# A change to a kernel

A Trainium2 kernel in raw Bass. Each change is traced through the code before it is run; then its result is given, and at the end why.

## The inputs

From the reference program:

~~~python
kernel_name = 'mk_gps_d1_gnn_r8_305a37'
~~~

The reference program's inputs, by name, type and shape:

~~~text
x: float32 [12500, 256]
src: int32 [200000]
dst: int32 [200000]
L0_gnn_weight: float32 [256, 256]
L0_gnn_attn_l: float32 [4, 64]
L0_gnn_attn_r: float32 [4, 64]
L0_mix_Wq: float32 [256, 256]
L0_mix_Wk: float32 [256, 256]
L0_mix_Wv: float32 [256, 256]
L0_mix_Wm: float32 [256, 256]
L0_mix_W1: float32 [512, 512]
L0_mix_W2: float32 [512, 256]
L0_mix_g1: float32 [256]
L0_mix_b1: float32 [256]
L0_mix_g2: float32 [256]
L0_mix_b2: float32 [256]
L0_ffn_sW1: float32 [256, 256]
L0_ffn_sb1: float32 [256]
L0_ffn_sW2: float32 [256, 128]
L0_ffn_sb2: float32 [128]
L0_ffn_sW3: float32 [128, 256]
L0_ffn_sb3: float32 [256]
L0_ffn_eW1: float32 [4, 256, 128]
L0_ffn_eb1: float32 [4, 128]
L0_ffn_eW2: float32 [4, 128, 64]
L0_ffn_eb2: float32 [4, 64]
L0_ffn_eW3: float32 [4, 64, 256]
L0_ffn_eb3: float32 [4, 256]
L0_ffn_gW: float32 [256, 4]
L0_ffn_gb: float32 [4]
~~~

## The kernel

This version passes the check below. Parts that the changes do not touch are left out, as marked.

~~~python
from contextlib import ExitStack
import concourse.bass as bass
from concourse import mybir
F32 = mybir.dt.float32
F32R = mybir.dt.float32r
I32 = mybir.dt.int32
ALU = mybir.AluOpType
ACT = mybir.ActivationFunctionType
AXX = mybir.AxisListType.X
N_NODES = 12500
C = 256
HEADS, HEAD_CH = 4, 64
MIX_HEADS, MIX_CH = 8, 32
EXPERTS, TOPK = 4, 2
LN_EPS, ATT_EPS = 1e-5, 1e-6
P = 128
R = 125
T = 4
GR = R * T
NG = N_NODES // GR
CK = C // P
BANK = 512
XT_W = C + HEADS
XA_W = XT_W + HEADS
KX_W = C + 2
W_AT, W_TOTAL = {}, 0
# ... lines 27 to 30 left out
def gps_layer(nc, A):
    ctx = ExitStack()
    with ctx:
        def sb(name, shape, dt=F32, stack=ctx):
            return stack.enter_context(nc.sbuf_tensor(name, shape, dt))
        sems = {}
        def sem(name):
            if name not in sems:
                sems[name] = ctx.enter_context(nc.semaphore("s_" + name))
            return sems[name]
        def need(eng, name, count):
            if not (isinstance(count, int) and count <= 0):
                eng.wait_ge(sem(name), count)
# ... lines 44 to 51 left out
        ident = sb("ident", [P, P])
        w_hi = sb("w_hi", [P, W_TOTAL], F32R)
        w_lo = sb("w_lo", [P, W_TOTAL], F32R)
        gate_w = sb("gate_w", [P, CK, P], F32R)
        out_bias = sb("out_bias", [P, C], F32R)
# ... lines 57 to 63 stand in the diff
        b2_bc = sb("b2_bc", [R, C])
        h_bias = sb("h_bias", [P, 4])
# ... lines 66 to 68 left out
        e2_bias = sb("e2_bias", [P, 2])
        gate_bias = sb("gate_bias", [P, 1])
# ... lines 71 to 77 stand in the diff
        mv = [sb(f"mv_{n}", [R, T, 2]) for n in "xmyzv"]
        rs = [sb(f"rs_{n}", [R, T]) for n in "xmyzv"]
        nm = [sb(f"nm_{n}", [R, T]) for n in "xmyzv"]
# ... lines 81 to 96 stand in the diff
        b1_col = sb("b1_col", [P, CK], stack=ctx1)
        gw_raw = sb("gw_raw", [P, CK, EXPERTS], stack=ctx1)
        ob_raw = sb("ob_raw", [P, C], stack=ctx1)
        ob_hi = sb("ob_hi", [P, C], F32R, stack=ctx1)
        w2_nmean = sb("w2_nmean", [P, 4], stack=ctx1)
        head_mask = sb("head_mask", [P, P], stack=ctx1)
        xn1 = [sb(f"xn1_{n}", [R, T, C], stack=ctx1) for n in range(2)]
# ... lines 104 to 109 left out
        k_lo = [sb(f"k_lo{n}", [R, T, C], F32R, stack=ctx1) for n in range(2)]
        xts = [sb(f"xts{n}", [R, T, XA_W], stack=ctx1) for n in range(2)]
        kx = sb("kx", [P, CK, KX_W], stack=ctx1)
# ... lines 113 to 128 stand in the diff
        h_lo = sb("h_lo", [P, 4, GR], F32R)
        z_hi = sb("z_hi", [P, CK, GR], F32R)
        z_lo = sb("z_lo", [P, CK, GR], F32R)
        s1_hi = sb("s1_hi", [P, 2, GR], F32R)
        s1_lo = sb("s1_lo", [P, 2, GR], F32R)
        e1_hi = sb("e1_hi", [P, 4, GR], F32R)
        e1_lo = sb("e1_lo", [P, 4, GR], F32R)
        s2_hi = sb("s2_hi", [P, GR], F32R)
# ... lines 137 to 143 stand in the diff
        soft_s = sb("soft_s", [R, 2, T])
        cmpb = sb("cmpb", [R, T, EXPERTS, 2, EXPERTS])
        rank = sb("rank", [R, T, EXPERTS])
# ... lines 147 to 153 stand in the diff
            return psum[:, b, 0:GR] if n is None else psum[:, b:b + n, 0:GR]
        def rowt(b, j, w=C):
            return psum[0:R, b + j // 2, (j % 2) * C:(j % 2) * C + w]
        def rows4(b):
            return psum[0:R, b:b + 2, :].rearrange("p b (j n) -> p (b j) n", j=2)
        def wslice(t, name, chunk, lo=0, n=None):
            at, cols = W_AT[name]
            at += chunk * cols + lo
            return t[:, at:at + (cols if n is None else n)]
        def split_mm(pe, out, w, x, first, last):
            (wh, wl), (xh, xl) = w, x
            pe.matmul(out, wh, xh, start=first, stop=False)
            pe.matmul(out, wh, xl, start=False, stop=False)
            return pe.matmul(out, wl, xh, start=False, stop=last)
        block = ctx.enter_context(nc.Block())
        def steps(eng, step, first, last):
            turns = (last - first) // 2
            with eng.Fori(first, first + 2 * turns, 2) as i:
                step(i, first % 2)
                step(i + 1, (first + 1) % 2)
            for i in range(first + 2 * turns, last):
                step(i, i % 2)
        def dma16(v, par):
            return 16 * (v // 2 + 1) if isinstance(v, int) else 8 * (v - par) + 16
        def load_idx(sp, v, par):
            sp.dma_start(idx[par][:, 0, :], src_rows[v]).then_inc(sem(f"idx{par}"), 16)
            sp.dma_start(idx[par][:, 1, :], dst_rows[v]).then_inc(sem(f"idx{par}"), 16)
        def wr(name, chunks):
            at, cols = W_AT[name]
# ... lines 183 to 211 left out
        for at in (0, 32, 64):
# ... lines 213 to 221 left out
        def _(sp):
            def load_x(v, par, prefix):
                sp.dma_start(xb[par][:], x_rows[v]).then_inc(sem(f"{prefix}{par}"), 16)
            load_x(0, 0, "x")
# ... lines 226 to 253 stand in the diff
                    load_idx(sp, i + 2, par)
                if c:
                    need(sp, "out", i - 1)
                    sp.dma_start(out_rows[i - 2], xmid[par][:]).then_inc(sem(f"st{par}"), 16)
                if a and more:
                    need(sp, "t", i + 1)
                    load_x(i + 2, par, "y")
# ... lines 261 to 268 left out
        def _(pe):
            def transposes(src, b, done):
                for c in range(CK):
                    for j in range(T):
                        last = pe.transpose(psum[:, b + c, j * R:(j + 1) * R], src[:, j, c * P:(c + 1) * P],
                                            ident[0:R, 0:R])
                last.then_inc(sem(done), 1)
# ... lines 276 to 297 left out
            def p1_kx(v, par, pair, first=False, last=False):
# ... lines 299 to 307 left out
                if pair == 1:
                    end.then_inc(sem("kx"), 1)
            def phase1(v, par, kx=True, more=True):
                p1_k(v, par)
                if more:
                    p1_transpose(v + 1, 1 - par)
                for pair in range(2):
# ... lines 315 to 320 stand in the diff
            phase1(0, 0, kx=False)
            phase1(1, 1)
            steps(pe, phase1, 2, NG - 1)
# ... lines 324 to 327 left out
            for o in range(4):
                for c in range(CK):
# ... lines 330 to 346 stand in the diff
            last.then_inc(sem("p1_pe"), 1)
            def w1_part(half, o, b, x):
                for c in range(CK):
                    k = 2 * half + c
# ... lines 351 to 362 stand in the diff
                if c:
                    need(pe, *(("s1_relu", 2 * (i - 1)), ("e1_relu", 4 * (i - 2) + 1))[pair])
                for j in (2 * pair, 2 * pair + 1):
                    for k in range(4):
# ... lines 367 to 373 stand in the diff
                    need(pe, "y", i - 1)
                    transposes(row_n, 0, "mt")
                    w1_part(0, 2, 6, xT)
# ... lines 377 to 383 left out
                        need(pe, "y", i - 1)
                    transposes(row_z, 0, "zt")
# ... lines 386 to 395 stand in the diff
                        need(pe, "h_relu", 4 * (i - 1) + 1)
                    else:
# ... lines 398 to 404 left out
                    hidden("sW1", 0, 0, 5, zT).then_inc(sem("s1_mm"), 1)
                    hidden("sW1", 0, 1, 0, zT).then_inc(sem("s1_mm"), 1)
                    need(pe, "lts", i - 1)
# ... lines 408 to 420 stand in the diff
                    for e in range(EXPERTS):
                        if e == 3:
                            need(pe, "l_read", i - 1)
                        hidden("eW1", 2 * e, 0, 1 + e, zT).then_inc(sem("e1_mm"), 1)
                if a:
                    need(pe, "q", i + 1)
                    for j in range(T):
                        for q in range(CK):
                            last = pe.matmul(psum[0:R, 6, j * MIX_HEADS:(j + 1) * MIX_HEADS], tile(qf, q, j),
                                             ksum_h[:, q, :], start=q == 0, stop=q == CK - 1)
                    last.then_inc(sem("den"), 1)
# ... lines 432 to 453 stand in the diff
                    for q in range(2):
                        need(pe, "e1_lo", 2 * (i - 2) + q + 1)
                        for m in range(2):
                            e = 2 * q + m
# ... lines 458 to 467 stand in the diff
                    for j in range(T):
                        for q in range(CK):
                            last = split_mm(pe, rowt(6, j), (tile(z_hi, q, j), tile(z_lo, q, j)),
# ... lines 471 to 478 left out
                    w1_part(0, 1, 5, xT)
                if c:
                    need(pe, "s2_lo", i - 1)
# ... lines 482 to 488 stand in the diff
                            need(pe, "e2_lo", i - 1)
                        for q in range(2):
                            last = split_mm(pe, out, (tile(h_hi, q, j), tile(h_lo, q, j)),
# ... lines 492 to 498 stand in the diff
            phase2(NG, NG % 2, a=False)
            phase2(NG + 1, (NG + 1) % 2, a=False, b=False)
        @block.scalar
        def _(act):
            def normalize(out, src, which, done):
                for j in range(T):
                    last = act.activation(out[:, j, :], src(j), ACT.Identity,
                                          bias=nm[which][:, j:j + 1], scale=rs[which][:, j:j + 1])
                last.then_inc(sem(done), 1)
# ... lines 508 to 512 left out
            def p1_copyT(v, par):
                need(act, "x1t", v + 1)
                need(act, "xt_mm", 2 * (v - 1))
                act.activation(x1T_hi[par][:], colT(0, 2), ACT.Copy).then_inc(sem("x1T_hi"), 1)
            def phase1(v, par, more=2):
                need(act, "k_mm", v + 1)
                need(act, "k_split", v)
                act.activation(kf[:], rows4(2), ACT.Exp).then_inc(sem("k_exp"), 1)
                if more >= 1:
                    p1_copyT(v + 1, 1 - par)
                for pair in range(2):
                    need(act, "xt_mm", 2 * v + pair + 1)
                    if pair == 0:
                        need(act, f"tab{par}", 2 * dma16(v - 2, par))
                    act.activation(xts[par][:, 2 * pair:2 * pair + 2, :], psum[0:R, 4:6, 0:XA_W],
                                   ACT.Copy).then_inc(sem("xts"), 1)
                if more >= 2:
                    p1_norm(v + 2, par)
# ... lines 531 to 537 left out
            for v in range(NG - 3, NG):
# ... lines 539 to 544 left out
                if v == NG - 1:
                    for c in range(CK):
                        act.activation(wslice(w_hi, "W1", 2 + c), wslice(w_raw, "W1", 2 + c), ACT.Identity,
# ... lines 548 to 555 stand in the diff
            def relu_split(out, hi, b, bias, count, mm, done):
                need(act, mm, count)
                act.activation(out, colT(b), ACT.Relu, bias=bias)
# ... lines 559 to 565 stand in the diff
                if c:
# ... lines 567 to 577 stand in the diff
                    if b:
                        relu_split(relu[0][:, o, :], h_hi[:, o, :], 4 + o, h_bias[:, o:o + 1],
                                   4 * (i - 1) + o + 1, "h_mm", "h_relu")
                    if c and o == 0:
                        need(act, "zt", i - 1)
                        act.activation(z_hi[:], colT(0, 2), ACT.Copy).then_inc(sem("z_hi"), 1)
                if b:
                    need(act, "e1_lo", 2 * (i - 2))
# ... lines 586 to 594 stand in the diff
                    need(act, "s2_lo", i - 2)
                    for o in range(2):
                        relu_split(relu[2][:, o, :], s1_hi[:, o, :], 5 if o == 0 else 0, s1_bias[:, o:o + 1],
# ... lines 598 to 601 left out
                if a:
                    need(act, "q_mm", i + 1)
                    need(act, "qz", i)
                    act.activation(qf[:], colT(6, 2), ACT.Exp).then_inc(sem("q_exp"), 1)
                if c:
                    for e in range(EXPERTS):
                        if e == 0:
                            need(act, *(("h_lo", 2 * (i - 1) + 1) if b else ("e2_lo", i - 2)))
                        if e == 2:
                            need(act, *(("h_lo", 2 * (i - 1) + 2) if b else ("e1_lo", 2 * (i - 2))))
                        relu_split(relu[e // 2][:, e % 2, :], e1_hi[:, e, :], 1 + e, e1_bias[:, e:e + 1],
                                   4 * (i - 2) + e + 1, "e1_mm", "e1_relu")
# ... lines 614 to 625 stand in the diff
                if c:
                    need(act, "s1_lo", i - 1)
                    relu_split(relu[2][:, 0, :], s2_hi[:], 4, s2_bias[:, 0:1], i - 1, "s2_mm", "s2_relu")
# ... lines 629 to 634 left out
                    act.activation(h_hi[:, 0:2, :], relu[0][:], ACT.Copy).then_inc(sem("e2_hi"), 1)
                if a:
                    need(act, "rs_m", i + 1)
# ... lines 638 to 644 stand in the diff
            phase2(NG, NG % 2, a=False)
            phase2(NG + 1, (NG + 1) % 2, a=False, b=False)
        @block.vector
        def _(dve):
            tt, ts, stt = dve.tensor_tensor, dve.tensor_scalar, dve.scalar_tensor_tensor
            def stats(which, tiles, src):
                for j in tiles:
                    dve.bn_stats(bn[which % 4][:, j, :], src(j))
            def aggregate(which, done):
                dve.drain()
                for j in range(T):
                    last = dve.bn_aggr(mv[which][:, j, :], bn[which % 4][:, j, :])
                last.then_inc(sem(done), 1)
# ... lines 658 to 677 left out
            tt(wx_lo[:], wx_raw[:], wx_hi[:], ALU.subtract).then_inc(sem("w_split1"), 1)
            p1_stats(1, 1)
            def p1_lowT(v, par):
                need(dve, "x1T_hi", v + 1)
                tt(x1T_lo[par][:], colT(0, 2), x1T_hi[par][:], ALU.subtract).then_inc(sem("x1T"), 1)
            def phase1(v, par, more=2):
                if more >= 2:
                    p1_stats(v + 2, par)
                need(dve, "kx", v - 1)
                need(dve, "xn1", v + 1)
                if isinstance(v, int) and v < 2:
                    need(dve, "xr_ones", 1)
                dve.tensor_copy(xr_hi[par][:, :, 0:C], xn1[par][:]).then_inc(sem("xr_hi"), 1)
                need(dve, "k_exp", v + 1)
                ts(kf[:], kf[:], 1.0, None, ALU.min)
                if more >= 1:
                    p1_lowT(v + 1, 1 - par)
                dve.drain()
                stt(kf[:], rows4(2), 1.0, kf[:], ALU.add, ALU.max).then_inc(sem("kf"), 1)
                dve.drain()
                dve.tensor_copy(k_hi[par][:], kf[:]).then_inc(sem("k_hi"), 1)
# ... lines 699 to 703 left out
            def small_constants():
# ... lines 705 to 710 left out
                for e in range(EXPERTS):
                    tt(gate_sel[:, e // 2, e % 2 * HEAD_CH:(e % 2 + 1) * HEAD_CH],
                       ident[:, e:e + 1].broadcast_to([P, HEAD_CH]),
                       ident[:, 32 + e:33 + e].broadcast_to([P, HEAD_CH]), ALU.add)
# ... lines 715 to 722 stand in the diff
                    dve.tensor_copy(out_bias[at:at + EXPERTS + 1, :], ob_raw[at:at + EXPERTS + 1, :])
                dve.tensor_copy(ob_hi[64:64 + EXPERTS + 1, :], ob_raw[64:64 + EXPERTS + 1, :])
                dve.reduce_sum(w2_nmean[:], w2, AXX)
                dve.drain()
                ts(w2_nmean[:], w2_nmean[:], -1.0 / C, None, ALU.mult).then_inc(sem("w2_mean"), 1)
                tt(gate_w[:, :, EXPERTS:2 * EXPERTS], gw_raw[:], gate_w[:, :, 0:EXPERTS], ALU.subtract)
                tt(out_bias[64:64 + EXPERTS + 1, :], ob_raw[64:64 + EXPERTS + 1, :], ob_hi[64:64 + EXPERTS + 1, :],
                   ALU.subtract)
# ... lines 731 to 737 stand in the diff
                            wslice(w_hi, "W2", k), ALU.add, ALU.subtract)
                if n == 2:
# ... lines 740 to 746 stand in the diff
                else:
# ... lines 748 to 753 stand in the diff
            per = MIX_HEADS // CK
            for q in range(CK):
# ... lines 756 to 762 stand in the diff
            tt(g_lo[:], psum[:, 5, :].rearrange("p (q n) -> p q n", q=CK), g_hi[:],
               ALU.subtract).then_inc(sem("g_split"), 1)
            dve.nop().then_inc(sem("p1_dve"), 1)
            def soft_chain_in(i, par, a, c):
# ... lines 767 to 774 left out
                if c:
                    tt(soft[:, 0, :, :], lt[:, :, 0:EXPERTS], soft[:, 0, :, :], ALU.add).then_inc(sem("l_read"), 1)
# ... lines 777 to 782 left out
                tt(s, s, m.unsqueeze(3).broadcast_to(s.shape), ALU.subtract).then_inc(sem("soft_sub"), 1)
            def soft_views(a, c):
                lo, hi = (0 if c else 1), (2 if a else 1)
# ... lines 786 to 807 left out
                dve.reduce_sum(rank[:], cmpb[:].rearrange("p t e n j -> p t e (n j)"), AXX)
# ... lines 809 to 815 stand in the diff
                dve.drain()
                dve.reciprocal(top_s[:], top_s[:])
                dve.drain()
                tt(top_e[:], top_e[:], top_s[:].unsqueeze(2).broadcast_to([R, T, EXPERTS]), ALU.mult)
                dve.drain()
# ... lines 821 to 828 stand in the diff
                dve.drain()
                dve.reciprocal(rden[:], rden[:])
# ... lines 831 to 843 stand in the diff
                for h in range(HEADS):
                    for j in range(T):
# ... lines 846 to 849 left out
                        else:
                            last = stt(gnn[:, j, :], part, al, gnn[:, j, :], ALU.mult, ALU.add)
# ... lines 852 to 858 stand in the diff
                if b:
                    graph_layer(i - 1, 1 - par)
# ... lines 861 to 869 stand in the diff
                if c:
                    compare(i)
                if a:
# ... lines 873 to 875 left out
                    stt(qf[:], colT(6, 2), 1.0, qf[:], ALU.add, ALU.max).then_inc(sem("q"), 1)
# ... lines 877 to 886 left out
                if a:
                    need(dve, "dx", i + 1)
                    tt(qf[:], qf[:], colT(6, 2), ALU.mult).then_inc(sem("q_den"), 1)
# ... lines 890 to 893 left out
                if a:
                    need(dve, "qz_hi", i + 1)
                    tt(z_lo[:], qf[:], z_hi[:], ALU.subtract).then_inc(sem("qz"), 1)
                if c:
                    need(dve, "e2_relu", 2 * (i - 1))
                    need(dve, "gb", i - 1)
                    tt(relu[0][:], relu[0][:], colT(4, 2), ALU.mult).then_inc(sem("e2g"), 1)
                if b:
                    need(dve, "rs_y", i)
                    need(dve, f"st{1 - par}", dma16(i - 3, 1 - par))
                    for j in range(T):
# ... lines 905 to 919 stand in the diff
                    tt(xmid[1 - par][:], xmid[1 - par][:], base[:], ALU.add).then_inc(sem("xmid"), 1)
# ... lines 921 to 929 left out
                if c:
                    need(dve, "out_mm", i - 1)
# ... lines 932 to 939 stand in the diff
            phase2(NG - 1, (NG - 1) % 2, more=False)
            phase2(NG, NG % 2, a=False)
            phase2(NG + 1, (NG + 1) % 2, a=False, b=False)
        @block.gpsimd
        def _(pool):
            ptt, pts = pool.tensor_tensor, pool.tensor_scalar
            def rstd(which, mvs, count, done, plus_one=None):
# ... lines 947 to 954 left out
                ptt(nm[which][:], nmean[which][:], rs[which][:], ALU.mult).then_inc(sem(done), 1)
# ... lines 956 to 959 left out
            pool.affine_select(out=ident[:], in_=ident[:], compare_op=ALU.not_equal, fill=1.0, base=0,
                               pattern=[[-1, P]], channel_multiplier=1).then_inc(sem("ident"), 1)
# ... lines 962 to 965 left out
            pool.memset(out_bias[:].bitcast(F32), 0.0).then_inc(sem("zeroed"), 1)
# ... lines 967 to 974 left out
            def phase1(v, par, more=True):
                if more:
                    p1_rstd(v + 2, par)
                need(pool, "xr_hi", v + 1)
                need(pool, "kx", v - 1)
                ptt(xr_lo[par][:, :, 0:C], xn1[par][:], xr_hi[par][:, :, 0:C], ALU.subtract).then_inc(sem("x_split"), 1)
                need(pool, "k_hi", v + 1)
                ptt(k_lo[par][:], kf[:], k_hi[par][:], ALU.subtract).then_inc(sem("k_split"), 1)
# ... lines 983 to 1007 stand in the diff
                        idx[par][:, 1, j:j + 1], 0)).then_inc(sem("gath"), 16)
                    pool.indirect_dma_start(ag[par][:, j, :], None, table_al.ap(), bass.IndirectOffsetOnAxis(
                        idx[par][:, 0, j:j + 1], 0)).then_inc(sem("gath"), 16)
            def low(out, src, hi, done):
                ptt(out, src, hi, ALU.subtract).then_inc(sem(done), 1)
            def phase2(i, par, a=True, b=True, c=True, more=True):
                if a:
                    gathers(par)
                if b:
                    for n in range(2):
                        need(pool, "h_relu", 4 * (i - 1) + 2 * n + 2)
                        low(h_lo[:, 2 * n:2 * n + 2, :], relu[n][:], h_hi[:, 2 * n:2 * n + 2, :], "h_lo")
                if c:
                    need(pool, "s1_relu", 2 * (i - 1))
                    low(s1_lo[:], relu[2][:], s1_hi[:], "s1_lo")
                if b:
                    need(pool, "t", i)
                    need(pool, "gnn", i)
                    bv = base[:].rearrange("p j (h d) -> p j h d", h=HEADS)
                    ptt(bv, bv, gnn[:].unsqueeze(2).broadcast_to([R, T, HEADS, HEAD_CH]),
                        ALU.add).then_inc(sem("base"), 1)
                if c:
                    for n in range(2):
                        need(pool, "e1_relu", 4 * (i - 2) + 2 * n + 2)
                        low(e1_lo[:, 2 * n:2 * n + 2, :], relu[n][:], e1_hi[:, 2 * n:2 * n + 2, :], "e1_lo")
                if a and more:
                    rs_of_x(i + 1, 1 - par)
                if b:
                    need(pool, "y", i - 1)
                    rstd(LY, "mv_y", i, "rs_y")
                if c:
                    need(pool, "s2_relu", i - 1)
                    low(s2_lo[:], relu[2][:, 0, :], s2_hi[:], "s2_lo")
                if a:
                    need(pool, "m_norm", i)
                    rstd(LM, "mv_m", i + 1, "rs_m")
                if b:
# ... lines 1045 to 1051 stand in the diff
            steps(pool, phase2, 3, NG - 1)
            phase2(NG - 1, (NG - 1) % 2, more=False)
# ... lines 1054 to 1073 left out
~~~

## The check

Each version is built for the chip and then run in the instruction-level simulator with its race detector on. The run must end, and the outputs must be finite and agree with the reference within bounds. A version can fail by a data race, a semaphore race, a deadlock, NaN or inf, wrong values, a read of memory that it has not written, or a refusal by the build. The simulator fills memory that was never written with NaN and refuses most reads of bytes that still belong to an earlier tile.

## Change 1, to the kernel above

~~~diff
--- before.py
+++ after.py
@@ -57,7 +57,6 @@
         gate_sel = sb("gate_sel", [P, 2, P], F32R)
         ksum_h = sb("ksum_h", [P, CK, MIX_HEADS])
         den_sel = sb("den_sel", [P, CK, P], F32R)
-        den_rows = sb("den_rows", [R, T, P])
         g_hi = sb("g_hi", [P, CK, C], F32R)
         g_lo = sb("g_lo", [P, CK, C], F32R)
         g2_bc = sb("g2_bc", [R, C])
@@ -71,7 +70,7 @@
         beats = sb("beats", [R, EXPERTS, 2, EXPERTS])
         neg_half = sb("neg_half", [R, T])
         eps = sb("eps", [R, T])
-        gate_rows = sb("gate_rows", [R, T, P])
+        scale_rows = sb("scale_rows", [R, T, P])
         rs1 = [sb(f"rs1_{n}", [R, T]) for n in range(2)]
         xb = [sb(f"xb{n}", [R, T, C]) for n in range(2)]
         bn = [sb(f"bn_{n}", [R, T, 6]) for n in "xmyz"]
@@ -81,16 +80,22 @@
         veps = [sb(f"veps_{n}", [R, T]) for n in "xmyzv"]
         nmean = [sb(f"nmean_{n}", [R, T]) for n in "xmyzv"]
         LX, LM, LY, LZ = (0, 4), 1, 2, 3
+        ctx0 = ExitStack()
+        wk_raw = sb("wk_raw", [P, CK, C], stack=ctx0)
+        wx_raw = sb("wx_raw", [P, CK, XA_W], stack=ctx0)
+        attn_bc = sb("attn_bc", [P, 2, C], stack=ctx0)
+        attn_prod = sb("attn_prod", [P, 2, CK, C], stack=ctx0)
+        ctx0.close()
+        row_n = sb("row_n", [R, T, C])
+        xT_hi = sb("xT_hi", [P, CK, GR], F32R)
+        xT_lo = sb("xT_lo", [P, CK, GR], F32R)
+        idx = [sb(f"idx{n}", [R, 2, T], I32) for n in range(2)]
         ctx1 = ExitStack()
         w_raw = sb("w_raw", [P, W_TOTAL], stack=ctx1)
-        wk_raw = sb("wk_raw", [P, CK, C], stack=ctx1)
         wk_hi = sb("wk_hi", [P, CK, C], F32R, stack=ctx1)
         wk_lo = sb("wk_lo", [P, CK, C], F32R, stack=ctx1)
-        wx_raw = sb("wx_raw", [P, CK, XA_W], stack=ctx1)
         wx_hi = sb("wx_hi", [P, CK, XA_W], F32R, stack=ctx1)
         wx_lo = sb("wx_lo", [P, CK, XA_W], F32R, stack=ctx1)
-        attn_bc = sb("attn_bc", [P, 2, C], stack=ctx1)
-        attn_prod = sb("attn_prod", [P, 2, CK, C], stack=ctx1)
         wv = sb("wv", [P, CK, C], stack=ctx1)
         wm = sb("wm", [P, CK, C], stack=ctx1)
         g1_col = sb("g1_col", [P, CK], stack=ctx1)
@@ -113,16 +118,13 @@
         kxT = sb("kxT", [P, CK, C], stack=ctx1)
         kvT = sb("kvT", [P, CK, P], stack=ctx1)
         ctx1.close()
-        row_n = sb("row_n", [R, T, C])
         row_z = sb("row_z", [R, T, C])
         base = sb("base", [R, T, C])
         xmid = [sb(f"xmid{n}", [R, T, C]) for n in range(2)]
-        xT_hi = sb("xT_hi", [P, CK, GR], F32R)
-        xT_lo = sb("xT_lo", [P, CK, GR], F32R)
         qf = sb("qf", [P, CK, GR])
         rden = sb("rden", [R, T, MIX_HEADS])
         rden_hi = sb("rden_hi", [R, T, MIX_HEADS], F32R)
-        rdenT = sb("rdenT", [P, GR], F32R)
+        scaleT = sb("scaleT", [P, GR], F32R)
         mT_hi = sb("mT_hi", [P, CK, GR], F32R)
         mT_lo = sb("mT_lo", [P, CK, GR], F32R)
         h_hi = sb("h_hi", [P, 4, GR], F32R)
@@ -137,7 +139,6 @@
         s2_lo = sb("s2_lo", [P, GR], F32R)
         relu = [sb(f"relu{n}", [P, 2, GR]) for n in range(3)]
         logits = sb("logits", [P, GR])
-        idx = [sb(f"idx{n}", [R, 2, T], I32) for n in range(2)]
         xg = [sb(f"xg{n}", [R, T, XT_W]) for n in range(2)]
         ag = [sb(f"ag{n}", [R, T, HEADS]) for n in range(2)]
         soft = sb("soft", [R, 2, T, 4])
@@ -147,7 +148,6 @@
         top_e = sb("top_e", [R, T, EXPERTS])
         top_s = sb("top_s", [R, T])
         top_hi = sb("top_hi", [R, T, EXPERTS], F32R)
-        gateT = sb("gateT", [P, GR], F32R)
         gnn = sb("gnn", [R, T, HEAD_CH])
         psum = ctx.enter_context(nc.psum_tensor("psum", [P, 8, BANK], F32))
         def colT(b, n=None):
@@ -226,28 +226,29 @@
             for to, of in first_loads:
                 sp.dma_start(to, of).then_inc(sem("w_first"), 16)
             load_x(1, 1, "x")
+            need(sp, "xn1", 1)
+            load_x(2, 0, "x")
             need(sp, "zeroed", 1)
             for to, of in later_loads:
                 sp.dma_start(to, of, allow_slow_non_contiguous=True).then_inc(sem("w_later"), 16)
-            def phase1(v, par, more=True):
-                if more:
-                    need(sp, "xn1", v + 1)
-                    load_x(v + 2, par, "x")
+            def phase1(v, par):
+                if not isinstance(v, int) or v + 3 < NG:
+                    need(sp, "xn1", v + 2)
+                    load_x(v + 3, 1 - par, "x")
+                elif v + 2 <= NG:
+                    need(sp, "xn1", v + 2)
+                    load_x((v + 3) % 2, (v + 3) % 2, "y")
+                    load_idx(sp, (v + 3) % 2, (v + 3) % 2)
                 need(sp, "xts", 2 * (v + 1))
                 sp.dma_start(xt_rows[v], xts[par][:, :, 0:XT_W]).then_inc(sem(f"tab{par}"), 16)
                 sp.dma_start(al_rows[v], xts[par][:, :, XT_W:XA_W]).then_inc(sem(f"tab{par}"), 16)
-            steps(sp, phase1, 0, NG - 3)
-            for v in range(NG - 3, NG):
-                phase1(v, v % 2, more=v + 2 < NG)
-            need(sp, "xn1", NG)
-            load_x(0, 0, "y")
-            load_x(1, 1, "y")
+            steps(sp, phase1, 0, NG - 5)
+            for v in range(NG - 5, NG):
+                phase1(v, v % 2)
             need(sp, "tab0", 32 * ((NG + 1) // 2))
             need(sp, "tab1", 32 * (NG // 2))
             sp.nop().then_inc(sem("tables"), 1)
             enter_phase2(sp)
-            load_idx(sp, 0, 0)
-            load_idx(sp, 1, 1)
             def phase2(i, par, a=True, c=True, more=True):
                 if a and more:
                     need(sp, "gath", 128 * (i + 1))
@@ -315,6 +316,20 @@
                     p1_table(v, par, pair)
                     if kx:
                         p1_kx(v - 1, 1 - par, pair, first=isinstance(v, int) and v == 1)
+            def hidden(name, chunk, o, b, x, n=CK):
+                for c in range(n):
+                    last = split_mm(pe, colT(b), (wslice(w_hi, name, chunk + c, o * P, P),
+                                                  wslice(w_lo, name, chunk + c, o * P, P)),
+                                    (x[0][:, c, :], x[1][:, c, :]), c == 0, c == n - 1)
+                return last
+            def p2_transpose_x(i):
+                need(pe, "x_norm", i + 1)
+                transposes(row_n, 2, "xt2")
+            def p2_q(i):
+                need(pe, "xT", i + 1)
+                for q in range(CK):
+                    last = hidden("Wq", 0, q, 6 + q, (xT_hi, xT_lo))
+                last.then_inc(sem("q_mm"), 1)
             need(pe, "ident", 1)
             p1_transpose(0, 0)
             need(pe, "w_split1", 1)
@@ -330,17 +345,21 @@
                     last = pe.matmul(psum[:, 0, o:o + 1], wslice(w_raw, "W1", 2 + c, o * P, P), b1_col[:, c:c + 1],
                                      start=c == 0, stop=c == CK - 1)
             last.then_inc(sem("hb_mm"), 1)
+            p2_transpose_x(0)
             need(pe, "kxs", 1)
+            need(pe, "xts", 2 * NG)
             for c in range(CK):
                 for q in range(CK):
-                    last = pe.transpose(psum[:, 2 + c, q * P:(q + 1) * P], kx[:, q, c * P:(c + 1) * P], ident[:])
+                    last = pe.transpose(psum[:, 4 + c, q * P:(q + 1) * P], kx[:, q, c * P:(c + 1) * P], ident[:])
             last.then_inc(sem("kxt_mm"), 1)
             need(pe, "kxT", 1)
             for q in range(CK):
                 for c in range(CK):
-                    last = pe.matmul(psum[:, 4, q * P:(q + 1) * P], wv[:, c, q * P:(q + 1) * P],
+                    last = pe.matmul(psum[:, 1, q * P:(q + 1) * P], wv[:, c, q * P:(q + 1) * P],
                                      kxT[:, c, q * P:(q + 1) * P], start=c == 0, stop=c == CK - 1)
             last.then_inc(sem("kv_mm"), 1)
+            need(pe, "w_lo", 2)
+            p2_q(0)
             need(pe, "kvT", 1)
             for q in range(CK):
                 last = pe.matmul(psum[:, 5, q * C:(q + 1) * C], kvT[:, q, :], wm[:, q, :], start=True, stop=True)
@@ -351,12 +370,6 @@
                     last = split_mm(pe, colT(b), (wslice(w_hi, "W1", k, o * P, P), wslice(w_lo, "W1", k, o * P, P)),
                                     (x[0][:, c, :], x[1][:, c, :]), k == 0, k == 3)
                 return last
-            def hidden(name, chunk, o, b, x, n=CK):
-                for c in range(n):
-                    last = split_mm(pe, colT(b), (wslice(w_hi, name, chunk + c, o * P, P),
-                                                  wslice(w_lo, name, chunk + c, o * P, P)),
-                                    (x[0][:, c, :], x[1][:, c, :]), c == 0, c == n - 1)
-                return last
             def w2_pair(i, pair, c):
                 if pair == 0:
                     need(pe, "h_lo", 2 * i)
@@ -367,7 +380,7 @@
                         last = split_mm(pe, rowt(0, j), (tile(h_hi, k, j), tile(h_lo, k, j)),
                                         (wslice(w_hi, "W2", k), wslice(w_lo, "W2", k)), k == 0, k == 3)
                 last.then_inc(sem("w2"), 1)
-            def phase2(i, par, a=True, b=True, c=True):
+            def phase2(i, par, a=True, b=True, c=True, started=False):
                 xT, mT, zT = (xT_hi, xT_lo), (mT_hi, mT_lo), (z_hi, z_lo)
                 if b:
                     need(pe, "m_norm", i)
@@ -386,10 +399,9 @@
                 if b:
                     for o in range(2, 4):
                         w1_part(1, o, 4 + o, mT).then_inc(sem("h_mm"), 1)
-                if a:
-                    need(pe, "x_norm", i + 1)
+                if a and not started:
                     need(pe, "out", i - 2)
-                    transposes(row_n, 2, "xt2")
+                    p2_transpose_x(i)
                 if c:
                     need(pe, "zT", i - 1)
                     if b:
@@ -408,13 +420,10 @@
                     for j in range(T):
                         last = pe.transpose(psum[0:R, 4, j * P:(j + 1) * P], logits[:, j * R:(j + 1) * R], ident[:])
                     last.then_inc(sem("ltt"), 1)
-                if a:
-                    need(pe, "xT", i + 1)
+                if a and not started:
                     if b:
                         need(pe, "h_relu", 4 * (i - 1) + 4)
-                    for q in range(CK):
-                        last = hidden("Wq", 0, q, 6 + q, xT)
-                    last.then_inc(sem("q_mm"), 1)
+                    p2_q(i)
                 if c:
                     if not a:
                         need(pe, "out", i - 2)
@@ -432,22 +441,22 @@
                 for pair in range(2):
                     if b:
                         w2_pair(i, pair, c)
-                    if a and pair == 0:
-                        need(pe, "den_rows", i + 1)
+                    if pair == 0:
+                        if c:
+                            need(pe, "gate_rows", i - 1)
+                        if a:
+                            need(pe, "den_rows", i + 1)
+                        elif b:
+                            need(pe, "h_relu", 4 * (i - 1) + 4)
                         for j in range(T):
-                            last = pe.transpose(psum[:, 7, j * R:(j + 1) * R], den_rows[:, j, :], ident[0:R, 0:R])
-                        last.then_inc(sem("dt"), 1)
+                            last = pe.transpose(psum[:, 7, j * R:(j + 1) * R], scale_rows[:, j, :], ident[0:R, 0:R])
+                        last.then_inc(sem("scale_t"), 1)
                     if a and pair == 1:
-                        need(pe, "rdenT", i + 1)
+                        need(pe, "scaleT", i + 1)
                         for q in range(CK):
-                            last = pe.matmul(colT(6 + q), den_sel[:, q, :], rdenT[:], start=True, stop=True)
+                            last = pe.matmul(colT(6 + q), den_sel[:, q, :], scaleT[:], start=True, stop=True)
                         last.then_inc(sem("dx"), 1)
                 if c:
-                    need(pe, "gate_rows", i - 1)
-                    need(pe, "s1_relu", 2 * (i - 1))
-                    for j in range(T):
-                        last = pe.transpose(psum[:, 5, j * R:(j + 1) * R], gate_rows[:, j, :], ident[0:R, 0:R])
-                    last.then_inc(sem("gt"), 1)
                     need(pe, "s1_lo", i - 1)
                     need(pe, "e1_relu", 4 * (i - 1))
                     hidden("sW2", 0, 0, 4, (s1_hi, s1_lo)).then_inc(sem("s2_mm"), 1)
@@ -458,10 +467,10 @@
                             last = split_mm(pe, colT(2 + q), (wslice(w_hi, "eW2", e), wslice(w_lo, "eW2", e)),
                                             (e1_hi[:, e, :], e1_lo[:, e, :]), m == 0, m == 1)
                         last.then_inc(sem("e2_mm"), 1)
-                    need(pe, "gateT", i - 1)
+                    need(pe, "scaleT", i + 1)
                     need(pe, "s2_relu", i - 1)
                     for q in range(2):
-                        last = pe.matmul(colT(4 + q), gate_sel[:, q, :], gateT[:], start=True, stop=True)
+                        last = pe.matmul(colT(4 + q), gate_sel[:, q, :], scaleT[:], start=True, stop=True)
                     last.then_inc(sem("gb"), 1)
                 if a:
                     need(pe, "qz", i + 1)
@@ -482,7 +491,7 @@
                     need(pe, "e2_relu", 2 * (i - 1))
                     for j in range(T):
                         out = rowt(2, j)
-                        pe.matmul(out, gateT[:, j * R:(j + 1) * R], out_bias[:], start=True, stop=False)
+                        pe.matmul(out, scaleT[:, j * R:(j + 1) * R], out_bias[:], start=True, stop=False)
                         split_mm(pe, out, (s2_hi[:, j * R:(j + 1) * R], s2_lo[:, j * R:(j + 1) * R]),
                                  (wslice(w_hi, "sW3", 0), wslice(w_lo, "sW3", 0)), False, False)
                         if j == 0:
@@ -492,7 +501,7 @@
                                             (wslice(w_hi, "eW3", q), wslice(w_lo, "eW3", q)), False, q == 1)
                     last.then_inc(sem("out_mm"), 1)
             need(pe, "g_split", 1)
-            phase2(0, 0, b=False, c=False)
+            phase2(0, 0, b=False, c=False, started=True)
             phase2(1, 1, c=False)
             phase2(2, 0)
             steps(pe, phase2, 3, NG)
@@ -548,8 +557,16 @@
                                        scale=g1_col[:, c:c + 1])
                 lo, hi = plain_parts[v - (NG - 3)]
                 act.activation(w_hi[:, lo:hi], w_raw[:, lo:hi], ACT.Copy).then_inc(sem("w_hi"), 1)
+            def p2_norm_x(i, par):
+                need(act, "rs_x", i + 1)
+                normalize(row_n, lambda j: xb[par][:, j, :], LX[par], "x_norm")
+            def p2_copy_xT(i):
+                need(act, "xt2", i + 1)
+                act.activation(xT_hi[:], colT(2, 2), ACT.Copy).then_inc(sem("xT_hi"), 1)
+            p2_norm_x(0, 0)
+            p2_copy_xT(0)
             need(act, "kxt_mm", 1)
-            act.activation(kxT[:], psum[:, 2:4, 0:C], ACT.Copy).then_inc(sem("kxT"), 1)
+            act.activation(kxT[:], psum[:, 4:6, 0:C], ACT.Copy).then_inc(sem("kxT"), 1)
             need(act, "p1_pe", 1)
             act.activation(g_hi[:], psum[:, 5, :].rearrange("p (q n) -> p q n", q=CK), ACT.Copy).then_inc(sem("g_hi"), 1)
             act.nop().then_inc(sem("p1_act"), 1)
@@ -559,7 +576,7 @@
                 act.activation(hi, colT(b), ACT.Relu, bias=bias).then_inc(sem(done), 1)
             def soft_part(a, c):
                 return soft[:, 0 if c else 1:2 if a else 1, :, :]
-            def phase2(i, par, a=True, b=True, c=True):
+            def phase2(i, par, a=True, b=True, c=True, started=False):
                 if b:
                     need(act, "mt", i)
                     act.activation(mT_hi[:], colT(0, 2), ACT.Copy).then_inc(sem("mT_hi"), 1)
@@ -567,11 +584,10 @@
                     need(act, "rs_z", i - 1)
                     need(act, "zt", i - 2)
                     normalize(row_z, lambda j: xmid[par][:, j, :], LZ, "z_norm")
-                if a:
-                    need(act, "rs_x", i + 1)
+                if a and not started:
                     if b:
                         need(act, "mt", i)
-                    normalize(row_n, lambda j: xb[par][:, j, :], LX[par], "x_norm")
+                    p2_norm_x(i, par)
                 if b:
                     need(act, "e2_lo", i - 2)
                 for o in range(2):
@@ -586,9 +602,8 @@
                     for o in range(2, 4):
                         relu_split(relu[1][:, o - 2, :], h_hi[:, o, :], 4 + o, h_bias[:, o:o + 1],
                                    4 * (i - 1) + o + 1, "h_mm", "h_relu")
-                if a:
-                    need(act, "xt2", i + 1)
-                    act.activation(xT_hi[:], colT(2, 2), ACT.Copy).then_inc(sem("xT_hi"), 1)
+                if a and not started:
+                    p2_copy_xT(i)
                 if c:
                     need(act, "lt", i - 1)
                     act.activation(logits[:], colT(4), ACT.Identity, bias=gate_bias[:, 0:1]).then_inc(sem("lts"), 1)
@@ -614,12 +629,8 @@
                         if e == 1:
                             need(act, "gates", i - 1)
                             act.activation(top_e[:], soft[:, 0, :, :], ACT.Exp).then_inc(sem("top_exp"), 1)
-                if a:
-                    need(act, "dt", i + 1)
-                    act.activation(rdenT[:], colT(7), ACT.Copy).then_inc(sem("rdenT"), 1)
-                if c:
-                    need(act, "gt", i - 1)
-                    act.activation(gateT[:], colT(5), ACT.Copy).then_inc(sem("gateT"), 1)
+                need(act, "scale_t", i + 1)
+                act.activation(scaleT[:], colT(7), ACT.Copy).then_inc(sem("scaleT"), 1)
                 if a:
                     need(act, "q_den", i + 1)
                     act.activation(z_hi[:], qf[:], ACT.Copy).then_inc(sem("qz_hi"), 1)
@@ -638,7 +649,7 @@
                     need(act, "xt2", i + 1)
                     normalize(row_n, lambda j: rowt(6, j), LM, "m_norm")
             enter_phase2(act)
-            phase2(0, 0, b=False, c=False)
+            phase2(0, 0, b=False, c=False, started=True)
             phase2(1, 1, c=False)
             phase2(2, 0)
             steps(act, phase2, 3, NG)
@@ -715,8 +726,8 @@
                 per = MIX_HEADS // CK
                 for h in range(MIX_HEADS):
                     tt(den_sel[:, h // per, h % per * MIX_CH:(h % per + 1) * MIX_CH],
-                       ident[:, h:h + 1].broadcast_to([P, MIX_CH]),
-                       ident[:, 32 + h:33 + h].broadcast_to([P, MIX_CH]), ALU.add)
+                       ident[:, 8 + h:9 + h].broadcast_to([P, MIX_CH]),
+                       ident[:, 40 + h:41 + h].broadcast_to([P, MIX_CH]), ALU.add)
                 need(dve, "zeroed", 1)
                 dve.tensor_copy(gate_w[:, :, 0:EXPERTS], gw_raw[:])
                 for at in (0, 32):
@@ -731,7 +742,7 @@
             def second_parts(n):
                 need(dve, "w_hi", n + 1)
                 lo, hi = plain_parts[n]
-                tt(w_lo[:, lo:hi], w_raw[:, lo:hi], w_hi[:, lo:hi], ALU.subtract)
+                tt(w_lo[:, lo:hi], w_raw[:, lo:hi], w_hi[:, lo:hi], ALU.subtract).then_inc(sem("w_lo"), 1)
                 if n == 1:
                     for k in range(4):
                         stt(wslice(w_lo, "W2", k), wslice(w_raw, "W2", k), w2_nmean[:, k:k + 1],
@@ -740,7 +751,18 @@
                     for c in range(CK):
                         stt(wslice(w_lo, "W1", 2 + c), wslice(w_raw, "W1", 2 + c), g1_col[:, c:c + 1],
                             wslice(w_hi, "W1", 2 + c), ALU.mult, ALU.subtract)
+            def x_stats(v, par):
+                need(dve, f"y{par}", dma16(v, par))
+                need(dve, "rs_x", v - 1)
+                stats(LX[par], range(T), lambda j: xb[par][:, j, :])
+                aggregate(LX[par], "mv_x")
+            def p2_lowT(i):
+                need(dve, "xT_hi", i + 1)
+                tt(xT_lo[:], colT(2, 2), xT_hi[:], ALU.subtract).then_inc(sem("xT"), 1)
             for v in range(NG - 3, NG):
+                if v == NG - 1:
+                    need(dve, "rs_x1", NG)
+                    x_stats(0, 0)
                 phase1(v, v % 2, more=NG - 1 - v)
                 if v == NG - 3:
                     small_constants()
@@ -748,6 +770,7 @@
                     second_parts(v - (NG - 3) - 1)
             need(dve, "kx", NG)
             dve.tensor_copy(kx[:], psum[:, 6:8, 0:KX_W]).then_inc(sem("kxs"), 1)
+            p2_lowT(0)
             need(dve, "hb_mm", 1)
             dve.tensor_copy(h_bias[:], psum[:, 0, 0:4])
             dve.drain()
@@ -756,7 +779,7 @@
                 ts(ksum_h[:, q, q * per:(q + 1) * per], head_mask[:, 0:P:MIX_CH], kx[:, q, C:C + 1], None, ALU.mult)
             need(dve, "kv_mm", 1)
             for q in range(CK):
-                last = tt(kvT[:, q, :], psum[:, 4, q * P:(q + 1) * P], head_mask[:], ALU.mult)
+                last = tt(kvT[:, q, :], psum[:, 1, q * P:(q + 1) * P], head_mask[:], ALU.mult)
             last.then_inc(sem("kvT"), 1)
             second_parts(2)
             need(dve, "g_hi", 1)
@@ -809,7 +832,7 @@
             def top_weights(i):
                 dve.drain()
                 need(dve, "top_exp", i - 1)
-                need(dve, "gt", i - 2)
+                need(dve, "scale_t", i)
                 stt(top_e[:], rank[:], float(TOPK), top_e[:], ALU.is_lt, ALU.mult)
                 dve.drain()
                 dve.reduce_sum(top_s[:], top_e[:], AXX)
@@ -821,8 +844,8 @@
                 dve.tensor_copy(top_hi[:], top_e[:])
                 dve.drain()
                 for at in (0, 64):
-                    dve.tensor_copy(gate_rows[:, :, at:at + EXPERTS], top_hi[:])
-                tt(gate_rows[:, :, 32:32 + EXPERTS], top_e[:], top_hi[:], ALU.subtract).then_inc(sem("gate_rows"), 1)
+                    dve.tensor_copy(scale_rows[:, :, at:at + EXPERTS], top_hi[:])
+                tt(scale_rows[:, :, 32:32 + EXPERTS], top_e[:], top_hi[:], ALU.subtract).then_inc(sem("gate_rows"), 1)
             def one_over_den(i):
                 need(dve, "den", i + 1)
                 ts(rden[:], psum[0:R, 6, 0:T * MIX_HEADS].rearrange("p (j h) -> p j h", j=T), ATT_EPS, None, ALU.add)
@@ -831,13 +854,8 @@
                 dve.drain()
                 dve.tensor_copy(rden_hi[:], rden[:])
                 dve.drain()
-                dve.tensor_copy(den_rows[:, :, 0:MIX_HEADS], rden_hi[:])
-                tt(den_rows[:, :, 32:32 + MIX_HEADS], rden[:], rden_hi[:], ALU.subtract).then_inc(sem("den_rows"), 1)
-            def x_stats(v, par):
-                need(dve, f"y{par}", dma16(v, par))
-                need(dve, "rs_x", v - 1)
-                stats(LX[par], range(T), lambda j: xb[par][:, j, :])
-                aggregate(LX[par], "mv_x")
+                dve.tensor_copy(scale_rows[:, :, 8:8 + MIX_HEADS], rden_hi[:])
+                tt(scale_rows[:, :, 40:40 + MIX_HEADS], rden[:], rden_hi[:], ALU.subtract).then_inc(sem("den_rows"), 1)
             def graph_layer(v, par):
                 dve.drain()
                 need(dve, "base", v)
@@ -852,7 +870,7 @@
                     if h == HEADS - 1:
                         last.then_inc(sem("gnn"), 1)
                     dve.drain()
-            def phase2(i, par, a=True, b=True, c=True, more=True):
+            def phase2(i, par, a=True, b=True, c=True, more=True, started=False):
                 if b:
                     need(dve, "mT_hi", i)
                     tt(mT_lo[:], colT(0, 2), mT_hi[:], ALU.subtract).then_inc(sem("mT"), 1)
@@ -861,9 +879,8 @@
                 if c:
                     need(dve, "z_hi", i - 1)
                     tt(z_lo[:], colT(0, 2), z_hi[:], ALU.subtract).then_inc(sem("zT"), 1)
-                if a:
-                    need(dve, "xT_hi", i + 1)
-                    tt(xT_lo[:], colT(2, 2), xT_hi[:], ALU.subtract).then_inc(sem("xT"), 1)
+                if a and not started:
+                    p2_lowT(i)
                 if a or c:
                     soft_chain_in(i, par, a, c)
                     soft_chain_out(i, a, c)
@@ -905,15 +922,15 @@
                         last = stt(xmid[1 - par][:, j, :], rowt(0, j), rs[LY][:, j:j + 1], g2_bc[:],
                                    ALU.mult, ALU.mult)
                     last.then_inc(sem("y"), 1)
+                if c:
+                    need(dve, "e2_hi", i - 1)
+                    tt(h_lo[:, 0:2, :], relu[0][:], h_hi[:, 0:2, :], ALU.subtract).then_inc(sem("e2_lo"), 1)
                 if a:
                     need(dve, "rs_m", i)
                     for pair in range(2):
                         need(dve, "m_mm", 2 * i + pair + 1)
                         stats(LM, (2 * pair, 2 * pair + 1), lambda j: rowt(6, j))
                     aggregate(LM, "mv_m")
-                if c:
-                    need(dve, "e2_hi", i - 1)
-                    tt(h_lo[:, 0:2, :], relu[0][:], h_hi[:, 0:2, :], ALU.subtract).then_inc(sem("e2_lo"), 1)
                 if b:
                     dve.drain()
                     need(dve, "base", i)
@@ -932,8 +949,7 @@
                     tt(xmid[par][:], xmid[par][:], rows4(2), ALU.add).then_inc(sem("out"), 1)
             enter_phase2(dve)
             need(dve, "masks", 1)
-            x_stats(0, 0)
-            phase2(0, 0, b=False, c=False)
+            phase2(0, 0, b=False, c=False, started=True)
             phase2(1, 1, c=False)
             phase2(2, 0)
             steps(dve, phase2, 3, NG - 1)
@@ -983,25 +999,27 @@
             p1_rstd(1, 1)
             phase1(0, 0)
             pool.memset(beats[:], 1.0)
-            pool.memset(gate_rows[:], 0.0)
-            pool.memset(den_rows[:], 0.0)
+            pool.memset(scale_rows[:], 0.0)
             pool.drain()
             for at in (0, 64):
-                pool.memset(gate_rows[:, :, at + EXPERTS:at + EXPERTS + 1], 1.0)
+                pool.memset(scale_rows[:, :, at + EXPERTS:at + EXPERTS + 1], 1.0)
             for n, sign in ((0, 1), (1, -1)):
                 last = pool.affine_select(out=beats[:, :, n, :], in_=beats[:, :, n, :], compare_op=ALU.is_gt, fill=0.0,
                                           base=0, pattern=[[sign, EXPERTS], [-sign, EXPERTS]], channel_multiplier=0)
             last.then_inc(sem("masks"), 1)
             phase1(1, 1)
             steps(pool, phase1, 2, NG - 3)
-            for v in range(NG - 3, NG):
-                phase1(v, v % 2, more=v + 2 < NG)
-            pool.nop().then_inc(sem("p1_pool"), 1)
             def rs_of_x(v, par):
                 need(pool, f"idx{par}", 2 * dma16(v, par))
                 need(pool, "t", v - 1)
                 need(pool, "gnn", v - 1)
                 rstd(LX[par], "mv_x", v + 1, "rs_x", plus_one=rs1[par])
+            for v in range(NG - 3, NG):
+                if v == NG - 1:
+                    need(pool, "xn1", NG)
+                    rs_of_x(0, 0)
+                phase1(v, v % 2, more=v + 2 < NG)
+            pool.nop().then_inc(sem("p1_pool"), 1)
             def gathers(par):
                 for j in range(T):
                     pool.indirect_dma_start(xg[par][:, j, :], None, table_xt.ap(), bass.IndirectOffsetOnAxis(
@@ -1045,7 +1063,6 @@
                     need(pool, "z_norm", i - 1)
                     rstd(LZ, "mv_z", i, "rs_z")
             enter_phase2(pool)
-            rs_of_x(0, 0)
             phase2(0, 0, b=False, c=False)
             phase2(1, 1, c=False)
             phase2(2, 0)
~~~

### Trace

1. The hunks, in order.
- Storage: `den_rows` and `gateT` go; `gate_rows` becomes `scale_rows`; `rdenT` becomes `scaleT`. A new `ctx0` holds `wk_raw`, `wx_raw`, `attn_bc` and `attn_prod`. It closes before `row_n`, `xT_hi`, `xT_lo` and `idx` are placed, with `ctx1` above them.
- SP: x loads run three ahead; the first y loads and idx loads move into phase 1.
- PE: helpers move; group 0's transpose (banks 2,3) and q product (banks 6,7) come before phase 2; `kxt` moves to banks 4,5 and `kv` to bank 1. One `scale_t` transpose in bank 7 replaces `dt` and `gt`.
- ACT: early `p2_norm_x(0)` and `p2_copy_xT(0)`; one `scaleT` copy.
- DVE: `den_sel` rows shift to 8.. and 40..; `w_lo` counts; `x_stats(0, 0)` and `p2_lowT(0)` come early; `e2_lo` precedes the m statistics.
- Pool: one memset; `rs_of_x(0, 0)` comes early.

2. Do the aliases collide? In bytes per partition, `wk_raw` is 2048, `wx_raw` 2*264*4=2112, `attn_bc` 2048 and `attn_prod` 4096, total 10304. Above the same base, `row_n` is 0-4096, `xT_hi` 4096-8096, `xT_lo` 8096-12096, and `idx` takes 64 bytes from 12096. So `idx` lies past the old raw data. `row_n` is first written by `p2_norm_x(0, 0)` after `need(act, "rs_x", i + 1)`. That comes from Pool after `mv_x`, which DVE signals at v=24, long after it consumed the raw weights. `xT_hi` and `xT_lo` come later still. `ctx1` moves by -2048-10304+12160 = -192 at its top, and phase 2 shrinks by 2048+2000. Space closes.

3. SP loads, NG=25. Up front x0 and x1, then x2 into `xb[0]` after `xn1`>=1. At v=0: `xn1`>=2, x3 into `xb[1]`. At v=19: x22 into `xb[0]`. At v=20: x23; at v=21: x24 into `xb[0]` after `xn1`>=23. At v=22: `xn1`>=24, y row 1 and idx 1 into parity 1; x23 is then normalized. At v=23: `xn1`>=25, y row 0 and idx 0. At v=24 the elif tests 26<=25 and is false. Every slot's last reader is covered. The first `need(sp, "xn1", 1)` now precedes `later_loads`; whether ACT waits for `w_later` before its first normalize is in left-out lines. The printed data path needs x and statistics only.

4. Can the early statistics deadlock? DVE at v=24 waits `rs_x1`>=25, then `y0`>=16. SP reaches that load after `xts`>=46 and `xn1`>=25, both produced by work for v=22 on ACT. Pool at v=24 waits `idx0`>=32, two DMAs of 16, then `mv_x`>=1; DVE gives it before its own phase1(24). No cycle. `mv[0]` is overwritten only after `rs_x1`=25, and `rs[0]` after `xn1`=25.

5. PSUM at the seam. Banks 2,3 held k, read by ACT Exp and the DVE `stt`. PE writes them in `p2_transpose_x(0)` after the last kx product, whose `k_lo` operand follows `kf`, `k_hi` and `k_split`; its wait line is left out. The `x_norm` wait also depends on DVE's early statistics, which come before phase1(24), so it does not itself cover that read. Banks 4,5: `need(pe, "xts", 2 * NG)` covers ACT's reads. Bank 1: x1T's readers fed finished products. `h_bias` is in bank 0, so DVE's read there does not meet `kv_mm`. Banks 6,7: `kxs` precedes `p2_q(0)`. Bank 5 for g: `kvT` follows `kxT`, so ACT's read is done.

6. The wait chain there: PE hb_mm, `x_norm`, xt2, kxs; ACT copies xT_hi; DVE gives kxs before `p2_lowT(0)`; PE `kxT`, kv_mm; then `w_lo`>=2. DVE's `second_parts` run n=0 at v=23 and n=1 at v=24, giving 2 before the loop ends. n=2 comes after kvT, and PE does not need it for q. Is Wq in parts 0 or 1? `plain_parts` is left out; the deliberate 2 of 3 fits that placement. DVE waited `w_hi` for those parts, so the high half is covered too.

7. Values in the merged rows. Gates use columns 0-3, 32-35, 64-67; ones sit at 4 and 68; denominators use 8-15 and 40-47. `gate_sel` has ones at rows e and 32+e, `den_sel` at 8+h and 40+h. `out_bias` is zeroed and written only at rows 0-4, 32-36 and 64-68, so denominators meet zero rows. The memset supplies unused columns, and `masks` precedes DVE's writes. In tail turns old denominators stay finite. Values agree.

8. Overwrites of `scale_rows`. `scale_t` is i+1 after turn i. At i=1 no gates are written; the denominators follow turn 0's `dx`, hence its transpose. At i=2, `top_weights` waits `scale_t`>=2. At i=26 it waits 26, turn 25's transpose. PE reads after `gate_rows`>=i-1 and `den_rows`>=i+1, so both halves belong to the right groups.

9. `scaleT` is rewritten after `scale_t`>=i+1. The previous out products precede that transpose on PE, and the Trainium skill's tensor-engine page states that matmuls complete in program order. `scaleT`>=i+1 is right for both readers, since ACT copies every turn from 0 to 26.

10. Bank 7. With a, q was read before `den_rows`. At i=25, `h_relu`>=4*24+4=100 covers h column 3. At i=26 the previous scaleT read was waited for before gb. The dropped `s1_relu` wait for bank 5 is implied by `s1_lo`, since Pool waits for `s1_relu` first; gb writes after it.

11. Does waiting for gates before w2 pair 1 hang? Top weights need `top_exp`; ACT gives it after e1 relu 1, fed by PE products issued before w2 pair 0. Those relus need `h_lo`, independent of w2. DVE's place for `top_weights` relative to its w2 statistics is left out. If it follows pair 1's statistics this would hang, but no printed line shows that.

12. The `e2_lo` move: `e2_hi` on ACT precedes `m_norm` and needs e2g, already issued by DVE. PE's m products need nothing after `e2_lo`, so the order is free of a cycle.

13. The forecast is a pass. The riskiest new access is the shared `scale_rows`, closed by `need(dve, "scale_t", i)` together with the previous `dx`. What remains open is the unseen DVE order and the unseen weight partition.

Verdict before the run: it passes the check (chance of passing: 77 in 100).

### Result

The version passed the check.

## Why change 1 passed

A near version failed with a data race:

~~~text
RaceCondition: Single-core race (core 0)
WRITE(mv_v) without proper synchronization with prior op READ(mv_v) which is Pool instruction #189, but this WRITE is only synchronized with Pool instructions through #180.
Prior Instruction I-4545 :  PL TensorTensor wait:S[s_mv_x]>=2 out=[dt.float32@veps_v_set:[[4, 125], [1, 4]]] in=[dt.float32@mv_v_set+1:[[8, 125], [2, 4]], dt.float32@eps_set:[[4, 125], [1, 4]]] op=AluOpType.add 
Current Instruction I-3294 : DVE BNStatsAggregate out=[dt.float32@mv_v_set:[[8, 125], [1, 2]]] in=[dt.float32@bn_x_set:[[24, 125], [1, 6]]] 
~~~

From that version to this one:

~~~diff
--- before.py
+++ after.py
@@ -950,5 +950,4 @@
             enter_phase2(dve)
             need(dve, "masks", 1)
-            x_stats(0, 0)
             phase2(0, 0, b=False, c=False, started=True)
             phase2(1, 1, c=False)
~~~

The easiest break is the counting of `mv_x` when group 0's statistics move into phase 1. `aggregate` adds one per call, and `rstd(LX[par], "mv_x", v + 1, "rs_x", plus_one=rs1[par])` takes count v+1 as proof that group v is ready. The deciding rule is in the code: one `x_stats` call per group. This version calls `x_stats(0, 0)` once, at v=24 behind `need(dve, "rs_x1", NG)`, and drops the old call after `need(dve, "masks", 1)`.

The near version kept both calls. Its second one raised `mv_x` to 2 with group 0's data in `mv_x_set`. Pool's I-4545, `wait:S[s_mv_x]>=2`, could then read `mv_v_set` before group 1's statistics. The writer I-3294 aggregates `bn_x_set` into `mv_v_set`, as `LX[1]` = 4 and `bn[4 % 4]` give. Its wait `need(dve, "rs_x", v - 1)` has count 0 at v=1, so `need` emits nothing, and the message finds it ordered only through Pool #180, before reader #189.

With one call, count 2 can come only from that aggregate, so the write precedes the read. The next write to `mv_v`, for group 3, waits `rs_x`>=2.

On a chip. No chip run of this version is shown, and a pass in the simulator leaves that open.

The trace in hindsight. The forecast was right. Step 4 came closest to the deciding place: it took the early `x_stats(0, 0)`, `mv_x`>=1 and `rs_x1`>=25 and found no cycle. It never counted the calls that raise `mv_x`, nor named the deleted second call, so the risk the near version shows stayed unexamined. Steps 3, 5, 6 and 11 touched left-out lines. Step 6 guessed that Wq lies in the first two parts, and step 11 left DVE's place for `top_weights` open. The pass settles the hang doubt of step 11 for the simulator and reports no race on the Wq low half or banks 2 and 3.

To carry over. When a producer call is moved earlier across a phase boundary, count every call that raises its semaphore and check that each waited value can be reached only through the call for that group; a leftover call shifts all later counts by one.
